# A change to a kernel

A Trainium2 kernel in Tile. Each change is traced through the code before it is run; then its result is given, and at the end why.

## The inputs

The reference program's inputs, by name, type and shape:

~~~text
L0_attn_x: float32 [4, 512, 256]
L0_attn_Wq_down: float32 [256, 48]
L0_attn_q_norm_w: float32 [48]
L0_attn_Wq_up: float32 [48, 2048]
L0_attn_Wq_rope: float32 [256, 1024]
L0_attn_Wkv_down: float32 [256, 64]
L0_attn_kv_norm_w: float32 [64]
L0_attn_Wk_up: float32 [64, 2048]
L0_attn_Wv_up: float32 [64, 2048]
L0_attn_Wk_rope: float32 [256, 1024]
L0_attn_Wout: float32 [2048, 256]
L0_ffn_gate_w: float32 [16, 256]
L0_ffn_W1: float32 [16, 176, 256]
L0_ffn_W2: float32 [16, 256, 176]
L0_ffn_W3: float32 [16, 176, 256]
L0_ffn_Ws1: float32 [352, 256]
L0_ffn_Ws2: float32 [256, 352]
L0_ffn_Ws3: float32 [352, 256]
L0_c: float32 [4, 256]
L0_wmod: float32 [256, 1536]
~~~

## The kernel

This version passes the check below. Parts that the changes do not touch are left out, as marked.

~~~python
from collections import deque
from contextlib import ExitStack
import numpy as np
import concourse.bass as bass
import concourse.tile as tile
from concourse import mybir
from concourse.bass import ts
from concourse.masks import make_identity
from concourse._compat import with_exitstack
F32 = mybir.dt.float32
I32 = mybir.dt.int32
AF = mybir.ActivationFunctionType
# ... lines 13 to 16 left out
P = 128
B, S, D = 4, 512, 256
NT = S // P
KD = D // P
H, HD, RD = 16, 128, 64
NPAIR = H // 2
DQ, DKV = 48, 64
E, I = 16, 176
NG, TOPG, TOPK = 4, 2, 4
SH = 2 * I
NB = B * NT
T = B * S
# ... lines 29 to 31 left out
CAP = T + P
XS = E * CAP + P
NTILE = (T * TOPK + E * (P - 1)) // P
EARLY = -((E * (P - 1) - (T - S) * TOPK) // P)
ROW = D + 2
# ... lines 37 to 46 left out
def adaln_block(ctx: ExitStack, tc: tile.TileContext, a: dict):
    nc = tc.nc
    const = ctx.enter_context(tc.tile_pool(name="const", bufs=1))
    ident = const.tile([P, P], F32, name="ident")
    make_identity(nc, ident)
    x = const.tile([P, B * NT, D], F32, name="x")
    gw = const.tile([P, KD, E], F32, name="gw")
    before = const.tile([P, E, E], F32, name="before")
    tri = const.tile([P, P], F32, name="tri")
    ones = const.tile([P, P], F32, name="ones")
    kth = const.tile([P, TOPK, E], F32, name="kth")
    first = const.tile([P, E], F32, name="first")
    number = const.tile([P, 1], F32, name="number")
    dest = const.tile([P, NB, TOPK], I32, name="dest")
    modT = const.tile([P, 4, B], F32, name="modT")
# ... lines 62 to 64 left out
    dram = ctx.enter_context(tc.tile_pool(name="dram", bufs=1, space=DRAM))
    xs = dram.tile([XS, ROW], F32, name="xs")
    ys = dram.tile([T * TOPK, D], F32, name="ys")
    modd = dram.tile([B, 4, D], F32, name="modd")
    h2d = dram.tile([B, P, KD, S], F32, name="h2d")
    tabs = [dram.tile([n, 2], I32, name=f"tab{i}") for i, n in enumerate((EARLY, NTILE - EARLY))]
    used = dram.tile([1, E], I32, name="used")
    rdd = dram.tile([B * NPAIR, 2 * NT, P], F32, name="rdd")
    fill = const.tile([P, ROW], F32, name="fill")
    taken = const.tile([P, E], F32, name="taken")
    psum = ctx.enter_context(tc.tile_pool(name="psum", bufs=2, space=PSUM))
    one = ctx.enter_context(tc.tile_pool(name="one", bufs=1))
    mw0 = ctx.enter_context(tc.tile_pool(name="mw0", bufs=MW[0]))
    x_dram = a["x"].rearrange("b (t p) d -> p (b t) d", p=P)
    out_dram = a["out"].rearrange("b (t p) d -> p (b t) d", p=P)
    def rsqrt(out, var, n):
        nc.gpsimd.tensor_tensor(out, var, half[:, 0:n], ALU.pow)
    def norm(pool, b, name, tag, out):
        st = pool.tile([P, NT, 6], F32, tag="st", name=f"st_{name}")
        mv = pool.tile([P, NT, 2], F32, tag="mv", name=f"mv_{name}")
# ... lines 85 to 91 stand in the diff
        rs = pool.tile([P, NT], F32, tag="rs", name=f"rs_{name}")
        rsqrt(rs, ve, NT)
        nb = pool.tile([P, NT], F32, tag="nb", name=f"nb_{name}")
        xn = pool.tile([P, NT, D], F32, tag=tag, name=f"xn_{name}")
        out.append(xn)
        yield
        nc.vector.scalar_tensor_tensor(nb, mv[:, :, 0], -1.0, rs, ALU.mult, ALU.mult)
        for t in range(NT):
            nc.scalar.activation(
                xn[:, t, :], x[:, b * NT + t, :], AF.Identity, bias=nb[:, t : t + 1], scale=rs[:, t : t + 1]
# ... lines 102 to 105 left out
    rows = {}
    def spread(b):
        rows[b] = one.tile([P, 3, D], F32, tag="rows", name=f"rows_{b}")
        nc.sync.dma_start(rows[b], modd[b : b + 1, 0:3, :].to_broadcast([P, 3, D]))
    def rank(name, s, n, out):
        r = one.tile([P, NT, n], F32, tag="rk", name=f"rk_{name}")
        out.append(r)
        for t in range(0, NT, 2):
            shape = [P, 2, n, n]
            sj = s[:, t : t + 2].unsqueeze(2).to_broadcast(shape)
            si = s[:, t : t + 2].unsqueeze(3).to_broadcast(shape)
# ... lines 117 to 132 stand in the diff
            nc.vector.tensor_reduce(r[:, t : t + 2], gr, AX.X, ALU.add)
            yield
    def route(b):
        xn = []
        yield from norm(one, b, f"f{b}", "xn", xn)
        xn = xn[0]
        h2T = one.tile([P, KD, S], F32, tag="h2T", name=f"h2T_{b}")
        engine = nc.gpsimd if b < B - 1 else nc.vector
        for t in range(NT):
            engine.tensor_tensor(xn[:, t, :], xn[:, t, :], rows[b][:, 2, :], ALU.mult)
# ... lines 143 to 148 stand in the diff
                nc.tensor.transpose(pt[:, ts(t, P)], xn[:, t, ts(k, P)], ident)
            yield
            nc.scalar.copy(h2T[:, k, :], pt)
        nc.sync.dma_start(h2d[b], h2T)
        yield
        pg = psum.tile([P, NT, E], F32, tag="st", bufs=4, name=f"pgate_{b}")
        for t in range(NT):
            for k in range(KD):
                nc.tensor.matmul(
                    pg[:, t, :], h2T[:, k, ts(t, P)], gw[:, k, :],
                    start=(k == 0), stop=(k == KD - 1),
                )
        yield
# ... lines 162 to 167 stand in the diff
            nc.scalar.activation(s, pg, AF.Sigmoid)
        yield
        gs = one.tile([P, NT, NG], F32, tag="gs", name=f"gs_{b}")
        nc.vector.tensor_reduce(gs, s.rearrange("p t (g e) -> p t g e", g=NG), AX.X, ALU.max)
        gm = []
        yield from rank(f"g{b}", gs, NG, gm)
        gm = gm[0]
        nc.vector.tensor_scalar(gm, gm, float(TOPG), None, ALU.is_lt)
        ms = one.tile([P, NT, E], F32, tag="ms", name=f"ms_{b}")
        nc.vector.tensor_tensor(
            ms.rearrange("p t (g e) -> p t g e", g=NG),
            s.rearrange("p t (g e) -> p t g e", g=NG),
            gm.unsqueeze(3).to_broadcast([P, NT, NG, E // NG]), ALU.mult,
# ... lines 181 to 183 left out
        r = r[0]
        sel = one.tile([P, NT, E], F32, tag="sel", name=f"sel_{b}")
        nc.vector.tensor_scalar(sel, r, float(TOPK), None, ALU.is_lt)
        upto = one.tile([P, NT + 1, E], F32, tag="upto", name=f"upto_{b}")
        nc.vector.tensor_copy(upto[:, 0, :], run)
        for t in range(NT):
            nc.vector.tensor_tensor(upto[:, t + 1, :], upto[:, t, :], sel[:, t, :], ALU.add)
# ... lines 191 to 199 stand in the diff
        nc.tensor.matmul(pp, ones, upto[:, 0:NT, :], start=False, stop=True)
        yield
        sv = one.tile([P, NT, 2, E], F32, tag="sv", name=f"sv_{b}")
        nc.vector.tensor_tensor(
            sv[:, :, 0, :], pp, first.unsqueeze(1).to_broadcast([P, NT, E]), ALU.add
        )
        nc.vector.tensor_tensor(sel, sel, s, ALU.mult)
        tot = one.tile([P, NT], F32, tag="tot", name=f"tot_{b}")
        nc.vector.tensor_reduce(tot, sel, AX.X, ALU.add)
        rt = one.tile([P, NT], F32, tag="rt", name=f"rt_{b}")
        nc.vector.reciprocal(rt, tot)
        nc.vector.tensor_tensor(
            sv[:, :, 1, :], sel, rt.unsqueeze(2).to_broadcast([P, NT, E]), ALU.mult
        )
        yield
        shape = [P, NT, TOPK, E]
        eq = one.tile(shape, F32, tag="eq", name=f"eqk_{b}")
        nc.vector.tensor_tensor(
# ... lines 218 to 224 stand in the diff
            nc.vector.tensor_tensor(
                m, eq, sv[:, :, i, :].unsqueeze(2).to_broadcast(shape), ALU.mult
            )
            nc.vector.tensor_reduce(sw[:, i], m, AX.X, ALU.add)
# ... lines 229 to 255 stand in the diff
    def schedule(late):
        n_tiles = NTILE - EARLY if late else EARLY
        pn = psum.tile([P, E], F32, tag="st", bufs=4, name=f"pn_{late}")
        nc.tensor.matmul(pn, ones, run, start=True, stop=True)
        yield
        def small(name, w, dt=F32):
            return one.tile([P, w], dt, tag=f"sch_{name}", name=f"{name}_{late}")
        v = nc.vector
        ni = small("ni", E, I32)
        if late:
            ui = small("ui", E, I32)
            v.tensor_tensor(ui, pn, first, ALU.add)
            nc.sync.dma_start(used, ui[0:1, :])
        v.tensor_scalar(ni, pn, float(P - 1) if late else 0.0, None, ALU.add)
# ... lines 270 to 272 left out
        if late:
            v.tensor_tensor(n, n, taken, ALU.subtract)
        m = one.tile([P, E, E], F32, tag="gr", name=f"m_{late}")
        v.tensor_tensor(m, before, n.unsqueeze(1).to_broadcast([P, E, E]), ALU.mult)
        yield
        starts = small("starts", E)
        v.tensor_reduce(starts, m, AX.X, ALU.add)
        ends = small("ends", E)
        v.tensor_tensor(ends, starts, n, ALU.add)
# ... lines 282 to 285 left out
        v.tensor_reduce(er[:, 0:1], done[:, 1:], AX.X, ALU.add)
# ... lines 287 to 289 left out
        if late:
            v.tensor_tensor(starts, starts, taken, ALU.subtract)
        else:
            v.tensor_scalar(taken, starts, -1.0, float(EARLY), ALU.mult, ALU.add)
            v.tensor_scalar(taken, taken, 0.0, None, ALU.max)
            v.tensor_tensor(taken, taken, n, ALU.min)
        v.tensor_tensor(its, its, starts, ALU.mult)
        past = small("past", 1)
        v.tensor_reduce(past, its, AX.X, ALU.add)
        yield
        v.tensor_tensor(past, number, past, ALU.subtract)
        v.tensor_scalar(past, past, float(P), None, ALU.mult)
        v.scalar_tensor_tensor(er[:, 1:2], er[:, 0:1], float(CAP), past, ALU.mult, ALU.add)
        v.tensor_scalar(er[:, 1:2], er[:, 1:2], float(E * CAP), None, ALU.min)
        v.tensor_scalar(er[:, 0:1], er[:, 0:1], float(E - 1), None, ALU.min)
        ei = small("ei", 2, I32)
        v.tensor_copy(ei, er)
        nc.sync.dma_start(tabs[late], ei[0:n_tiles, :])
    def pad(g):
        _, v = nc.values_load_multi_w_load_instructions(
            used[:, ts(g, NT)], engines=[mybir.EngineType.SP], min_val=0, max_val=E * CAP,
            skip_runtime_bounds_check_because="at most T tokens choose an expert",
        )
        for i, r in enumerate(v):
# ... lines 314 to 326 stand in the diff
        big = actx.enter_context(tc.tile_pool(name="big", bufs=2))
        tmp = actx.enter_context(tc.tile_pool(name="tmp", bufs=2))
        wdown = aw.tile([P, KD, DKV + DQ], F32, name="wdown")
        wqr = aw.tile([P, KD, H * RD], F32, name="wqr")
        wkr = aw.tile([P, KD, H * RD], F32, name="wkr")
        rope = aw.tile([P, 2, S], F32, name="rope")
        wqk = aw.tile([P, NPAIR, P], F32, name="wqk")
        cq = aw.tile([P, NT, P], F32, name="cq")
        wvo = aw.tile([P, NPAIR, D], F32, name="wvo")
        qn = aw.tile([DQ, 1], F32, name="qn")
        kvn = aw.tile([P, 1], F32, name="kvn")
        cT = aw.tile([P, KD, B], F32, name="cT")
        sc = aw.tile([P, KD, B], F32, name="sc")
        kb = [aw.tile([P, 2, S], F32, name=f"kb{i}") for i in range(2)]
        ckT = aw.tile([P, S], F32, name="ckT")
        wm = a["wmod"].rearrange("(k p) n -> p k n", p=P)
        room = tmp.tile([P, 4, KD, 2 * D], F32, tag="et", name="room", bufs=1)
# ... lines 344 to 350 stand in the diff
        nc.sync.dma_start(wmod[0], wm[:, :, 0 : 2 * D])
        nc.sync.dma_start(wdown, a["wdown"].rearrange("(k p) n -> p k n", p=P))
        nc.sync.dma_start(kvn, a["kvn"])
        nc.sync.dma_start(qn, a["qn"])
        nc.sync.dma_start(wqr, a["wqr"].rearrange("(k p) n -> p k n", p=P))
        nc.sync.dma_start(wq, a["wqT"].rearrange("(h p) r -> p h r", p=P))
# ... lines 357 to 363 stand in the diff
        nc.gpsimd.memset(cq, 0.0)
        def rest():
            for i in range(2):
                nc.sync.dma_start(wmod[1 + i], wm[:, :, (2 + 2 * i) * D : (4 + 2 * i) * D])
            for b in range(1, B):
                nc.sync.dma_start(x[:, ts(b, NT), :], x_dram[:, ts(b, NT), :])
            nc.sync.dma_start(gw, a["gw"].rearrange("(k p) n -> p k n", p=P))
            for t, n in ((before, "before"), (tri, "tri"), (ones, "ones"), (kth, "kth"), (first, "first"), (number, "number"), (dest, "dest")):
                nc.sync.dma_start(t, a[n])
        def modulate():
            nc.scalar.activation(sc, cT, AF.Silu)
            pm = psum.tile([P, 4, B], F32, tag="st", bufs=4, name="pm")
            for m in range(4):
                for k in range(KD):
                    nc.tensor.matmul(
                        pm[:, m, :], wmod[0][:, k, ts(m, P)], sc[:, k, :],
# ... lines 380 to 382 left out
            nc.vector.tensor_scalar(modT[:, 2:4, :], modT[:, 2:4, :], 1.0, None, ALU.add)
        def absorb():
            for g in range(2):
                pq = psum.tile([DQ, NPAIR, DKV], F32, tag="st", bufs=4, name=f"pwqk_{g}")
                for i in range(NPAIR):
                    nc.tensor.matmul(
                        pq[:, i, :], wq[:, g * NPAIR + i, :], wk[:, g * NPAIR + i, :],
                        start=True, stop=True,
                    )
                nc.vector.tensor_scalar(
                    wqk[0:DQ, ts(g, NPAIR // 2), :].rearrange("p j (i r) -> p (j i) r", i=2),
                    pq, qn, SCALE, ALU.mult, ALU.mult,
                )
        def gates():
            for g in range(NPAIR // 2):
                pv = psum.tile([P, 2, D], F32, tag="st", bufs=4, name=f"pwvo_{g}")
                for i in range(2):
# ... lines 400 to 406 stand in the diff
            mod = one.tile([B, 4, D], F32, tag="h2T", name="mod")
            for i in range(2):
                pg = psum.tile([B, 2, D], F32, tag="st", bufs=4, name=f"pg_{i}")
                for k in range(KD):
                    nc.tensor.matmul(
                        pg.rearrange("b i d -> b (i d)"), sc[:, k, :], wmod[1 + i][:, k, :],
                        start=(k == 0), stop=(k == KD - 1),
# ... lines 414 to 416 left out
            nc.vector.tensor_scalar(mod[:, 2], mod[:, 2], 1.0, None, ALU.add)
            for i in (0, 3):
                yield
                g = mod[:, i]
                sign = tmp.tile([B, D], F32, tag="sign", name=f"sign_{i}", bufs=1)
                nc.vector.tensor_scalar(sign, g, 0.0, 2.0, ALU.is_ge, ALU.mult)
                nc.vector.tensor_scalar(sign, sign, -1.0, None, ALU.add)
                nc.vector.tensor_tensor(g, g, sign, ALU.mult)
                nc.vector.scalar_tensor_tensor(g, g, 0.25, sign, ALU.max, ALU.mult)
            nc.sync.dma_start(modd, mod)
            nc.sync.dma_start(fill, a["fill"])
            nc.sync.dma_start(xs[E * CAP : XS, :], fill)
        st = {}
        def down(b):
            hT = big.tile([P, KD, S], F32, tag="hT", name=f"hT_{b}")
            d = st[b] = dict(hT=hT, qb={}, ctxT={})
            xn = []
            yield from norm(one, b, f"a{b}", "xn", xn)
            xn = xn[0]
            for k in range(KD):
                pt = psum.tile([P, S], F32, tag="st", bufs=4, name=f"pt_{b}_{k}")
                for t in range(NT):
                    nc.tensor.transpose(pt[:, ts(t, P)], xn[:, t, ts(k, P)], ident)
# ... lines 440 to 444 left out
            pd = psum.tile([P, NT, DKV + DQ], F32, tag="st", bufs=4, name=f"pd_{b}")
            for t in range(NT):
                for k in range(KD):
                    nc.tensor.matmul(
                        pd[:, t, :], hT[:, k, ts(t, P)], wdown[:, k, :],
                        start=(k == 0), stop=(k == KD - 1),
                    )
# ... lines 452 to 457 stand in the diff
            ss = one.tile([P, 2, NT], F32, tag="ss", name=f"ss_{b}")
            nc.vector.tensor_reduce(ss[:, 0, :], sq[:, :, 0:DKV], AX.X, ALU.add)
            nc.vector.tensor_reduce(ss[:, 1, :], sq[:, :, DKV:], AX.X, ALU.add)
            nc.vector.tensor_scalar(ss[:, 0, :], ss[:, 0, :], 1.0 / DKV, RMS_EPS, ALU.mult, ALU.add)
            nc.vector.tensor_scalar(ss[:, 1, :], ss[:, 1, :], 1.0 / DQ, RMS_EPS, ALU.mult, ALU.add)
            rr = one.tile([P, 2, NT], F32, tag="rr", name=f"rr_{b}")
            rsqrt(rr.rearrange("p c t -> p (c t)"), ss.rearrange("p c t -> p (c t)"), 2 * NT)
            yield
            ckv = d["ckv"] = big.tile([P, NT, 2, DKV], F32, tag="ckv", name=f"ckv_{b}")
            rk = rr[:, 0, :].unsqueeze(2).to_broadcast([P, NT, DKV])
            for i in range(2):
                nc.vector.tensor_tensor(ckv[:, :, i, :], cr[:, :, 0:DKV], rk, ALU.mult)
            yield
            pk = psum.tile([P, S], F32, tag="st", bufs=4, name=f"pk_{b}")
            for t in range(NT):
                nc.tensor.transpose(pk[:, ts(t, P)], ckv[:, t].rearrange("p i r -> p (i r)"), ident)
            nc.vector.tensor_tensor(
                cq[:, :, 0:DQ], cr[:, :, DKV:], rr[:, 1, :].unsqueeze(2).to_broadcast([P, NT, DQ]), ALU.mult
            )
            yield
            pc = psum.tile([P, S], F32, tag="st", bufs=4, name=f"pc_{b}")
            for t in range(NT):
                nc.tensor.transpose(pc[:, ts(t, P)], cq[:, t, :], ident)
            nc.scalar.activation(ckT, pk, AF.Copy, scale=kvn)
            yield
            cqT = d["cqT"] = big.tile([P, S], F32, tag="cqT", name=f"cqT_{b}")
            nc.scalar.copy(cqT, pc)
        def keys(i):
            for s in range(2):
                r = slice(s * 64, s * 64 + 64)
                nc.gpsimd.tensor_copy(kb[i][r, s, :], ckT[r, :])
        def turned(b, j, which):
            d = st[b]
            if which == "q":
                d["qb"][j] = big.tile([P, 2, S], F32, tag="qb", name=f"qb_{b}_{j}")
            w, dst = (wqr, d["qb"][j]) if which == "q" else (wkr, kb[j % 2])
            pp = psum.tile([P, S], F32, tag="proj", name=f"pp{which}_{b}_{j}")
            for k in range(KD):
# ... lines 496 to 522 stand in the diff
            nc.tensor.matmul(
                pc, st[b]["qb"][j][:, s, ts(t, P)], kb[j % 2][:, s, :], start=True, stop=True
            )
            return pc
        def soft(g, slot, pc):
            nm = tmp.tile([P, 1], F32, tag="nm", name=f"nm_{g}_{slot}", bufs=4)
            nc.vector.tensor_reduce(nm, pc, AX.X, ALU.max, negate=True)
            if slot == 0:
                den[g] = tmp.tile([P, 2 * NT], F32, tag="den", name=f"den_{g}", bufs=2)
                at[g] = tmp.tile([P, NT, 2, NT, NT, 32], F32, tag="a", name=f"a_{g}")
            if g < LASTP:
                e = tmp.tile([P, S], F32, tag="e", name=f"e_{g}_{slot}", bufs=4)
            else:
                e = at[g].rearrange("p l s h t j -> p (l s h t j)")[:, ts(slot, S)]
            nc.scalar.activation(e, pc, AF.Exp, bias=nm, accum_out=den[g][:, slot : slot + 1])
            es[g, slot] = e
            def after():
                s, t = divmod(slot, NT)
                if g == LASTP:
                    rd = tmp.tile([P, 1], F32, tag="rd1", name=f"rd_{g}_{slot}", bufs=4)
                    nc.vector.reciprocal(rd, den[g][:, slot : slot + 1])
                    nc.vector.tensor_scalar(e, e, rd, None, ALU.mult)
                    return
                nc.vector.transpose(
                    at[g][:, :, s, :, t, :].rearrange("p l h j -> p h l j"),
                    e.rearrange("p (h l j) -> p h l j", l=NT, j=32),
                )
                if slot == 2 * NT - 1:
                    move(g)
            return after
        def move(g):
            rd = tmp.tile([P, 2 * NT], F32, tag="rd", name=f"rd_{g}", bufs=2)
            nc.vector.reciprocal(rd, den[g])
            rds[g] = rd
            et[g] = tmp.tile([P, NT, 2, NT, P], F32, tag="et", name=f"et_{g}", bufs=1)
            for q in range(NT):
                for l in range(NT):
                    nc.sync.dma_start(
                        et[g][ts(l, 32), q].rearrange("p s h n -> p (s h n)"),
                        at[g][ts(q, 32), l].rearrange("p s h t j -> p (s h t j)"),
                    )
        def everywhere(g):
            pr = psum.tile([2 * NT, P], F32, tag="st", bufs=4, name=f"prd_{g}")
            nc.tensor.transpose(pr, rds[g], ident)
            rdT = tmp.tile([2 * NT, P], F32, tag="rdT", name=f"rdT_{g}", bufs=1)
            rdb[g] = tmp.tile([P, S], F32, tag="rdb", name=f"rdb_{g}", bufs=1)
            def after():
                nc.scalar.copy(rdT, pr)
                nc.sync.dma_start(rdd[g], rdT)
                for s in range(2):
                    nc.sync.dma_start(
                        rdb[g][ts(s, 64), :],
                        rdd[g, ts(s, NT), :].rearrange("t p -> (t p)").unsqueeze(0).to_broadcast([64, S]),
                    )
            return after
        def flip(g, s, k, vector):
            pt = psum.tile([P, S], F32, tag="st", bufs=4, name=f"ptr_{g}_{s}_{k}")
            for t in range(NT):
                nc.tensor.transpose(pt[:, ts(t, P)], es[g, s * NT + t][:, ts(k, P)], ident)
            if (s, k) == (0, 0):
                et[g] = tmp.tile([P, NT, 2, NT, P], F32, tag="et", name=f"et_{g}", bufs=1)
# ... lines 584 to 587 left out
            else:
                nc.scalar.copy(out, pt)
        def values(g):
            b, j = pairs[g]
            d = st[b]
            cx = psum.tile([P, S], F32, tag="proj", name=f"cx_{g}")
# ... lines 594 to 600 left out
            def after():
                ctxT = d["ctxT"][j] = big.tile([P, S], F32, tag="ctxT", name=f"ctxT_{g}")
                out = ctxT.rearrange("p (t q j) -> p q t j", q=NT, j=32)
                v = cx.rearrange("p (q t j) -> p q t j", q=NT, j=32)
                if g == LASTP:
                    nc.vector.tensor_copy(out, v)
                else:
                    nc.vector.tensor_tensor(
# ... lines 609 to 618 stand in the diff
                ]
                for po in d["po"]:
                    nc.tensor.matmul(
# ... lines 622 to 651 stand in the diff
                step(kind)
        first_down = down(0)
        for _ in range(5):
            next(first_down)
        modulate()
        nc.gpsimd.tensor_scalar(wqr, wqr, SCALE, None, ALU.mult)
        for _ in range(4):
            next(first_down)
        turned(0, 0, "q")()
        absorb()
        turned_k = turned(0, 0, "k")
        for _ in first_down:
# ... lines 664 to 670 stand in the diff
        LASTP = len(pairs) - 1
        den, at, es, et, rds, rdb = {}, {}, {}, {}, {}, {}
        then_do = []
        ahead = None
# ... lines 675 to 712 stand in the diff
            f()
        values(LASTP - 1)()
        step_all("route")
# ... lines 716 to 727 stand in the diff
        at = i - EARLY * late
        n = min(AHEAD, (NTILE - EARLY if late else EARLY) - at)
        _, v = nc.values_load_multi_w_load_instructions(
            tabs[late][at : at + n, :].rearrange("i c -> (i c)").unsqueeze(0),
            engines=[mybir.EngineType.SP], min_val=0, max_val=E * CAP,
            skip_runtime_bounds_check_because="both are clamped where they are computed",
        )
        for k in range(n):
            e = nc.s_assert_within(
                v[2 * k], 0, E - 1, skip_runtime_bounds_check_because="clamped where it is computed"
            )
            found[i + k] = e, v[2 * k + 1]
    def load(i):
        late = int(i >= EARLY)
# ... lines 742 to 746 left out
        nc.sync.dma_start(we, a["we"][bass.ds(e, 1)].rearrange("o p n -> p (o n)"))
        wl = pool.tile([I2, 2 * D], F32, tag="wl", name=f"wl_{i}")
        nc.sync.dma_start(wl, a["wl"][bass.ds(e, 1)].rearrange("o p n -> p (o n)"))
        xt = pool.tile([P, ROW], F32, tag="xt", name=f"xt_{i}")
        d = nc.sync.dma_start(xt, xs[bass.ds(r, P), :])
        if not late:
            tc.declare_no_dep(d.ins, group="late", reason="the last batch's rows come behind these")
            tc.add_to_no_dep_group("early", d.ins)
        return xt, we, wl
    def turn(xt, i):
        px = psum.tile([P, KD, P], F32, tag="st", bufs=4, name=f"px_{i}")
        for k in range(KD):
            nc.tensor.transpose(px[:, k, :], xt[:, ts(k, P)], ident)
# ... lines 760 to 762 left out
    def hidden(i, xT, we):
# ... lines 764 to 771 left out
        nc.vector.tensor_tensor(g, g, ph[:, I:], ALU.mult)
        return g
    def back(i, g):
        pg = psum.tile([I2, 2, P], F32, tag="st", bufs=4, name=f"pgT_{i}")
        for f in range(2):
            nc.tensor.transpose(pg[:, f, :], g[:, ts(f, I2)], ident)
        gT = mt.tile([I2, 2, P], F32, tag="gT", name=f"gT_{i}")
        nc.scalar.copy(gT, pg)
        return gT
    def output(i, gT, xt, we, wl):
        py = psum.tile([P, D], F32, tag=f"po{i % 2}", bufs=1, name=f"py_{i}")
        for f in range(2):
            nc.tensor.matmul(py, gT[:, f, :], wl[:, ts(f, D)], start=(f == 0), stop=(f == 1))
        y = mt.tile([P, D], F32, tag="y", name=f"y_{i}", bufs=12)
        nc.scalar.activation(y, py, AF.Copy, scale=xt[:, D : D + 1])
        s = nc.gpsimd.indirect_dma_start(
            out=ys[:, :],
            out_offset=bass.IndirectOffsetOnAxis(ap=xt[:, D + 1 : D + 2].bitcast(I32), axis=0),
            in_=y, in_offset=None, bounds_check=T * TOPK - 1, oob_is_err=False,
        )
        tc.declare_no_dep(s.ins, group="out", reason="each row is written once")
        tc.add_to_no_dep_group("out", s.ins)
    loaded, turned, g = {}, {}, {}
    ws13 = mt.tile([P, KD, 2 * SH], F32, name="ws13", bufs=1)
    ws2 = mt.tile([P, NFS, D], F32, name="ws2", bufs=1)
    gb = mt.tile([P, B, D], F32, name="gb", bufs=1)
    h2T = []
    late_rows = [mt.tile([P, TOPK, ROW], F32, tag=f"h{t}", name=f"hl_{t}", bufs=1) for t in range(NT)]
    last = route(B - 1)
    for i in range(-2, NTILE):
        if i + 2 < NTILE:
            loaded[i + 2] = load(i + 2)
            turned[i + 2] = turn(loaded[i + 2][0], i + 2)
        if i >= 0:
            gT = back(i, g.pop(i))
        if 0 <= i + 1 < NTILE:
            g[i + 1] = hidden(i + 1, turned.pop(i + 1), loaded[i + 1][1])
        if i >= 0:
            output(i, gT, *loaded.pop(i))
# ... lines 811 to 816 stand in the diff
                ws2[:, 0 : NFS - 1, :], a["ws2"][0 : (NFS - 1) * P, :].rearrange("(f p) d -> p f d", p=P)
            )
            nc.sync.dma_start(ws2[0:LASTS, NFS - 1, :], a["ws2"][(NFS - 1) * P : SH, :])
            nc.sync.dma_start(gb, modd[:, 3, :].unsqueeze(0).to_broadcast([P, B, D]))
            for b in range(B):
                h2T.append(mt.tile([P, KD, S], F32, tag=f"h{b}", name=f"h2_{b}", bufs=1))
                nc.sync.dma_start(h2T[b], h2d[b])
    order.close()
    def combine(t):
        yt = mt.tile([P, TOPK, D], F32, tag="yt", name=f"yt_{t}", bufs=4)
        nc.sync.dma_start(
            yt, ys[t * P * TOPK : (t + 1) * P * TOPK, :].rearrange("(p k) d -> p k d", k=TOPK)
        )
        nc.vector.tensor_tensor(yt[:, 0:2, :], yt[:, 0:2, :], yt[:, 2:4, :], ALU.add)
        nc.gpsimd.tensor_tensor(yt[:, 0, :], yt[:, 0, :], yt[:, 1, :], ALU.add)
        nc.vector.tensor_tensor(yt[:, 0, :], yt[:, 0, :], gb[:, t // NT, :], ALU.mult)
        nc.gpsimd.tensor_tensor(x[:, t, :], x[:, t, :], yt[:, 0, :], ALU.add)
    def shared(b):
        gs = []
        for f in range(NFS):
            m = P if f < NFS - 1 else LASTS
            p = [psum.tile([P, S], F32, tag=("st", "proj")[i], bufs=(4, 2)[i], name=f"ps{i}_{b}_{f}") for i in range(2)]
# ... lines 839 to 844 left out
            g = mt.tile([P, S], F32, tag="sg", name=f"sg_{b}_{f}", bufs=6)
            nc.scalar.activation(g[0:m, :], p[0][0:m, :], AF.Silu)
            nc.vector.tensor_tensor(g[0:m, :], g[0:m, :], p[1][0:m, :], ALU.mult)
            gs.append(g)
        for t in range(NT):
            pz = psum.tile([P, D], F32, tag="st", bufs=4, name=f"pz_{b}_{t}")
            for f in range(NFS):
                m = P if f < NFS - 1 else LASTS
                nc.tensor.matmul(
                    pz, gs[f][0:m, ts(t, P)], ws2[0:m, f, :], start=(f == 0), stop=(f == NFS - 1)
                )
            z = mt.tile([P, D], F32, tag="z", name=f"z_{b}_{t}", bufs=4)
            nc.vector.tensor_tensor(z, pz, gb[:, b, :], ALU.mult)
            nc.vector.tensor_tensor(z, z, x[:, b * NT + t, :], ALU.add)
            nc.sync.dma_start(out_dram[:, b * NT + t, :], z)
    for b in range(B):
# ... lines 861 to 863 left out
def _rope_tables():
    f32 = np.float32
    freqs = f32(1.0) / f32(THETA) ** (np.arange(0, RD, 2, dtype=f32) / f32(RD))
    ang = np.outer(np.arange(S, dtype=f32), freqs.astype(f32)).astype(f32).astype(np.float64)
    cos = np.repeat(np.cos(ang).T, 2, axis=0)
    sin = np.repeat(np.sin(ang).T, 2, axis=0)
    sin[1::2] *= -1.0
    both = np.stack([np.tile(cos, (2, 1)), np.tile(sin, (2, 1))], axis=1)
    return np.ascontiguousarray(both.astype(f32))
def kernel(**inputs):
# ... lines 874 to 876 left out
    def swap_pairs(w):
        return w.reshape(D, NPAIR, 2, RD)[:, :, ::-1].reshape(D, H * RD)
    w13 = np.concatenate([v["L0_ffn_W1"], v["L0_ffn_W3"]], axis=1).transpose(0, 2, 1)
    w2 = v["L0_ffn_W2"].transpose(0, 2, 1)
    fill = np.zeros((P, ROW), np.float32)
    fill[:, D + 1] = np.full(P, NOWHERE, np.int32).view(np.float32)
    token = np.arange(T, dtype=np.int32).reshape(NB, P).T
# ... lines 884 to 924 left out
~~~

## The check

Each version is built for the chip and then run in the instruction-level simulator with its race detector on. The run must end, and the outputs must be finite and agree with the reference within bounds. A version can fail by a data race, a semaphore race, a deadlock, NaN or inf, wrong values, a read of memory that it has not written, or a refusal by the build. The simulator fills memory that was never written with NaN and refuses most reads of bytes that still belong to an earlier tile. Tile gives a tile its slot at its first write; tiles of one tag take their slots in the order in which the code first writes them, while other ready work may be reordered; a deadlock over slots is found when the kernel is built.

## Change 1, to the kernel above

~~~diff
--- before.py
+++ after.py
@@ -85,7 +85,7 @@
         for t in range(NT):
             nc.vector.bn_stats(st[:, t, :], x[:, b * NT + t, :])
             nc.vector.bn_aggr(mv[:, t, :], st[:, t, :])
-            if t % 2:
+            if t == 1:
                 yield
         ve = pool.tile([P, NT], F32, tag="ve", name=f"ve_{name}")
         nc.vector.tensor_scalar(ve, mv[:, :, 1], LN_EPS, None, ALU.add)
@@ -117,16 +117,12 @@
             gr = one.tile(shape, F32, tag="gr", name=f"gr_{name}_{t}")
             eq = one.tile(shape, F32, tag="eq", name=f"eq_{name}_{t}")
             nc.vector.tensor_tensor(gr, sj, si, ALU.is_gt)
-            if n > NG:
-                yield
             nc.vector.tensor_tensor(eq, sj, si, ALU.is_equal)
             if n > NG:
                 yield
             nc.vector.tensor_tensor(
                 eq, eq, before[:, 0:n, 0:n].unsqueeze(1).to_broadcast(shape), ALU.mult
             )
-            if n > NG:
-                yield
             nc.vector.tensor_tensor(gr, gr, eq, ALU.add)
             if n > NG:
                 yield
@@ -143,6 +139,7 @@
             engine.tensor_tensor(xn[:, t, :], xn[:, t, :], rows[b][:, 1, :], ALU.add)
             if b == B - 1 or t % 2:
                 yield
+        yield
         for k in range(KD):
             pt = psum.tile([P, S], F32, tag="st", bufs=4, name=f"pf_{b}_{k}")
             for t in range(NT):
@@ -162,6 +159,7 @@
         s = one.tile([P, NT, E], F32, tag="s", name=f"s_{b}")
         if b < B - 1:
             nc.scalar.activation(s, pg, AF.Exp, scale=-1.0)
+            yield
             nc.vector.tensor_scalar(s, s, 1.0, None, ALU.add)
             nc.vector.reciprocal(s, s)
         else:
@@ -191,9 +189,6 @@
         nc.vector.tensor_copy(run, upto[:, NT, :])
         if b == B - 1:
             yield from schedule(1)
-            for g in range(E // NT):
-                yield
-                pad(g)
         yield
         pp = psum.tile([P, NT, E], F32, tag="st", bufs=4, name=f"ppos_{b}")
         nc.tensor.matmul(pp, tri, sel, start=True, stop=False)
@@ -218,7 +213,6 @@
             eq, r.unsqueeze(2).to_broadcast(shape), kth.unsqueeze(1).to_broadcast(shape),
             ALU.is_equal,
         )
-        yield
         sw = one.tile([P, 2, NT, TOPK], F32, tag="sw", name=f"sw_{b}")
         for i in range(2):
             m = one.tile(shape, F32, tag="gr", name=f"mk_{b}_{i}")
@@ -229,27 +223,29 @@
             yield
         si = one.tile([P, NT, TOPK], I32, tag="si", name=f"si_{b}", bufs=2)
         nc.vector.tensor_copy(si, sw[:, 0])
+        yield
         for t in range(NT):
-            if b < B - 1:
-                h = one.tile([P, TOPK, ROW], F32, tag="hr", name=f"hr_{b}_{t}")
-            else:
-                h = late_rows[t]
-            nc.scalar.copy(h[:, :, 0:D], xn[:, t, :].unsqueeze(1).to_broadcast([P, TOPK, D]))
-            nc.vector.tensor_copy(h[:, :, D], sw[:, 1, t, :])
-            nc.vector.tensor_copy(h[:, :, D + 1].bitcast(I32), dest[:, b * NT + t, :])
-            for k in range(TOPK):
-                i = nc.gpsimd.indirect_dma_start(
-                    out=xs[:, :],
-                    out_offset=bass.IndirectOffsetOnAxis(ap=si[:, t, k : k + 1], axis=0),
-                    in_=h[:, k, :], in_offset=None, bounds_check=XS - 1, oob_is_err=False,
-                )
-                tc.declare_no_dep(i.ins, group="scatter", reason="each row is written once")
-                tc.add_to_no_dep_group("scatter", i.ins)
-                tc.declare_no_dep(i.ins, group="pad", reason="those rows are no token's")
-                if b == B - 1:
-                    tc.add_to_no_dep_group("late", i.ins)
-            yield
-            if b < B - 1:
+            for k2 in range(0, TOPK, 2):
+                if b < B - 1:
+                    h = one.tile([P, 2, ROW], F32, tag="hr", name=f"hr_{b}_{t}_{k2}", bufs=2)
+                else:
+                    h = late_rows[t][:, k2 : k2 + 2, :]
+                nc.scalar.copy(h[:, :, 0:D], xn[:, t, :].unsqueeze(1).to_broadcast([P, 2, D]))
+                nc.vector.tensor_copy(h[:, :, D], sw[:, 1, t, k2 : k2 + 2])
+                nc.vector.tensor_copy(h[:, :, D + 1].bitcast(I32), dest[:, b * NT + t, k2 : k2 + 2])
+                yield "scatter"
+                for k in range(2):
+                    n = (b * NT + t) * TOPK + k2 + k
+                    track = (n % E * CAP + (1 + n // E) * P) * ROW
+                    to = xs[0:P, :]
+                    to = bass.AP(to.tensor, to.offset, to.ap, dep_tracking_offset=track)
+                    i = nc.gpsimd.indirect_dma_start(
+                        out=to,
+                        out_offset=bass.IndirectOffsetOnAxis(ap=si[:, t, k2 + k : k2 + k + 1], axis=0),
+                        in_=h[:, k, :], in_offset=None, bounds_check=XS - 1, oob_is_err=False,
+                    )
+                    if b == B - 1:
+                        tc.add_to_no_dep_group("late", i.ins)
                 yield
         if b == B - 2:
             yield from schedule(0)
@@ -314,13 +310,11 @@
             to = xs[bass.ds(r, P - 1), :]
             to = bass.AP(to.tensor, to.offset, to.ap, dep_tracking_offset=(NT * g + i) * CAP * ROW)
             d = nc.sync.dma_start(to, fill[0 : P - 1, :])
-            tc.declare_no_dep(d.ins, group="scatter", reason="these rows are no token's")
             tc.declare_no_dep(d.ins, group="early", reason="early tiles hold tokens alone")
-            tc.add_to_no_dep_group("pad", d.ins)
             tc.add_to_no_dep_group("late", d.ins)
     order = ExitStack()
     order.enter_context(
-        tc.manual_schedule(engines={getattr(mybir.EngineType, e) for e in ("PE", "DVE", "Activation", "SP")})
+        tc.manual_schedule(engines={getattr(mybir.EngineType, e) for e in ("PE", "DVE", "Activation", "Pool", "SP")})
     )
     with ExitStack() as actx:
         aw = actx.enter_context(tc.tile_pool(name="aw", bufs=1))
@@ -344,7 +338,7 @@
         wmod = [room[:, i] for i in range(3)]
         wk = room[:, 3].rearrange("p k n -> p (k n)").rearrange("p (h r) -> p h r", r=DKV)
         wq = one.tile([P, H, DQ], F32, tag="h2T", name="wq")
-        wv = one.tile([P, H, DKV], F32, tag="hr", name="wv")
+        wv = [one.tile([P, H // 2, DKV], F32, tag="hr", name=f"wv{i}", bufs=2) for i in range(2)]
         wo = tmp.tile([P, H, D], F32, tag="a", name="wo")
         nc.sync.dma_start(cT, a["cT"].rearrange("(k p) b -> p k b", p=P))
         nc.sync.dma_start(x[:, 0:NT, :], x_dram[:, 0:NT, :])
@@ -357,7 +351,9 @@
         nc.sync.dma_start(wk, a["wkT"].rearrange("(h p) r -> p h r", p=P))
         nc.sync.dma_start(rope, a["rope"])
         nc.sync.dma_start(wkr, a["wkr"].rearrange("(k p) n -> p k n", p=P))
-        nc.sync.dma_start(wv, a["wvT"].rearrange("(h p) r -> p h r", p=P))
+        wvT = a["wvT"].rearrange("(h p) r -> p h r", p=P)
+        for i in range(2):
+            nc.sync.dma_start(wv[i], wvT[:, ts(i, H // 2), :])
         nc.sync.dma_start(wo, a["wo"].rearrange("(h p) d -> p h d", p=P))
         nc.vector.memset(run, 0.0)
         nc.gpsimd.memset(wqk, 0.0)
@@ -400,7 +396,7 @@
                     for s in range(2):
                         h = 4 * g + 2 * i + s
                         nc.tensor.matmul(
-                            pv[s * 64 : (s + 1) * 64, i, :], wv[:, h, :], wo[:, h, :], start=True, stop=True,
+                            pv[s * 64 : (s + 1) * 64, i, :], wv[h // NPAIR][:, h % NPAIR, :], wo[:, h, :], start=True, stop=True,
                         )
                 yield
                 nc.vector.tensor_scalar(wvo[:, ts(g, 2), :], pv, kvn, None, ALU.mult)
@@ -452,6 +448,7 @@
             yield
             cr = one.tile([P, NT, DKV + DQ], F32, tag="cr", name=f"cr_{b}")
             nc.scalar.copy(cr, pd)
+            yield
             sq = one.tile([P, NT, DKV + DQ], F32, tag="sq", name=f"sq_{b}")
             nc.vector.tensor_tensor(sq, cr, cr, ALU.mult)
             yield
@@ -496,27 +493,25 @@
                 nc.tensor.matmul(
                     pp, w[:, k, ts(j, P)], d["hT"][:, k, :], start=(k == 0), stop=(k == KD - 1)
                 )
+            t0 = tmp.tile([P, S], F32, tag="t0", name=f"t0{which}_{b}_{j}", bufs=1)
+            nc.scalar.copy(t0, pp)
             def after():
-                t0 = tmp.tile([P, S], F32, tag="t0", name=f"t0{which}_{b}_{j}", bufs=1)
-                nc.scalar.copy(t0, pp)
                 t1 = tmp.tile([P, S], F32, tag="t1", name=f"t1{which}_{b}_{j}", bufs=1)
                 nc.gpsimd.tensor_tensor(t1, t0, rope[:, 0, :], ALU.mult)
                 t2 = tmp.tile([P, S], F32, tag="t2", name=f"t2{which}_{b}_{j}", bufs=1)
                 nc.vector.tensor_tensor(t2, pp, rope[:, 1, :], ALU.mult)
-                t3 = tmp.tile([P, S], F32, tag="t3", name=f"t3{which}_{b}_{j}", bufs=1)
+                t3 = tmp.tile([P, S], F32, tag="t3", name=f"t3{which}_{b}_{j}")
                 nc.vector.stream_shuffle(t3, t2, SWAP)
+                nc.gpsimd.tensor_tensor(dst[64:128, 0, :], t1[64:128, :], t3[64:128, :], ALU.add)
                 nc.gpsimd.tensor_tensor(dst[0:64, 1, :], t1[0:64, :], t3[0:64, :], ALU.add)
-                nc.gpsimd.tensor_tensor(dst[64:128, 0, :], t1[64:128, :], t3[64:128, :], ALU.add)
             return after
         def absorbed(b, j):
             d = st[b]
             qb = d["qb"][j]
             pa = psum.tile([P, S], F32, tag="proj", name=f"pa_{b}_{j}")
             nc.tensor.matmul(pa, wqk[:, j, :], d["cqT"], start=True, stop=True)
-            def after():
-                nc.scalar.copy(qb[0:64, 0, :], pa[0:64, :])
-                nc.scalar.copy(qb[64:128, 1, :], pa[64:128, :])
-            return after
+            nc.scalar.copy(qb[0:64, 0, :], pa[0:64, :])
+            nc.scalar.copy(qb[64:128, 1, :], pa[64:128, :])
         def score(b, j, slot):
             s, t = divmod(slot, NT)
             pc = psum.tile([P, S], F32, tag="st", bufs=4, name=f"psc_{b}_{j}_{slot}")
@@ -609,10 +604,10 @@
                         out, v, rdb[g].rearrange("p (t q j) -> p q t j", q=NT, j=32), ALU.mult
                     )
             return after
-        def project(g, ts2):
+        def project(g, t):
             b, j = pairs[g]
             d = st[b]
-            if j == 0 and 0 in ts2:
+            if (j, t) == (0, 0):
                 d["po"] = [
                     psum.tile([P, 2, D], F32, tag=f"po{t2}", bufs=1, name=f"po_{b}_{t2}")
                     for t2 in range(NT // 2)
@@ -622,30 +617,30 @@
                         po.rearrange("p t d -> p (t d)"), wqk[64:65, 0, :],
                         wqk[64:65, 0:NT, :].rearrange("p j r -> p (j r)"), start=True, stop=False,
                     )
-            for t2 in ts2:
-                for t in (2 * t2, 2 * t2 + 1):
-                    nc.tensor.matmul(
-                        d["po"][t2][:, t % 2, :], d["ctxT"][j][:, ts(t, P)], wvo[:, j, :],
-                        start=False, stop=(j == NPAIR - 1 and t % 2 == 1),
-                    )
-            def after():
-                for t2 in ts2:
-                    if j == NPAIR - 1:
-                        o = one.tile([P, 2, D], F32, tag=("o", "sq")[t2], name=f"o_{b}_{t2}")
-                        nc.vector.tensor_tensor(
-                            o, d["po"][t2], rows[b][:, 0, :].unsqueeze(1).to_broadcast([P, 2, D]), ALU.mult
-                        )
-                        xs = x[:, b * NT + 2 * t2 : b * NT + 2 * t2 + 2, :]
-                        nc.gpsimd.tensor_tensor(xs, xs, o, ALU.add)
-            return after
+            t2 = t // 2
+            nc.tensor.matmul(
+                d["po"][t2][:, t % 2, :], d["ctxT"][j][:, ts(t, P)], wvo[:, j, :],
+                start=False, stop=(j == NPAIR - 1 and t % 2 == 1),
+            )
+            if j == NPAIR - 1 and t % 2:
+                o = one.tile([P, 2, D], F32, tag=("gr", "eq")[t2], name=f"o_{b}_{t2}")
+                nc.vector.tensor_tensor(
+                    o, d["po"][t2], rows[b][:, 0, :].unsqueeze(1).to_broadcast([P, 2, D]), ALU.mult
+                )
+                xb = x[:, b * NT + 2 * t2 : b * NT + 2 * t2 + 2, :]
+                nc.gpsimd.tensor_tensor(xb, xb, o, ALU.add)
         steps = {"down": deque(), "route": deque()}
-        def step(kind):
+        held = {}
+        def step(kind, free=True):
             q = steps[kind]
             while q:
+                if held.get(kind) and not free:
+                    return
                 try:
-                    next(q[0])
+                    held[kind] = next(q[0])
                     return
                 except StopIteration:
+                    held[kind] = None
                     q.popleft()
         def step_all(kind):
             while steps[kind]:
@@ -664,7 +659,7 @@
             pass
         turned_k()
         keys(0)
-        absorbed(0, 0)()
+        absorbed(0, 0)
         rest()
         steps["route"].append(gates())
         pairs = [(b, j) for b in range(B) for j in range(NPAIR)]
@@ -675,38 +670,42 @@
         for g, (b, j) in enumerate(pairs):
             then = pairs[g + 1] if g < LASTP else None
             for slot in range(2 * NT):
-                if (j, slot) == (0, 0) and b + 1 < B:
+                if (j, slot) == (2 if b == 0 else 0, 0) and b + 1 < B:
                     steps["down"].append(down(b + 1))
-                if (j, slot) == (2, 0) and b:
+                if (j, slot) == (2, 1) and b:
                     steps["route"].append(route(b - 1))
                 if (j, slot) == (6, 0):
                     spread(b)
                 todo, then_do = then_do, []
                 pc = ahead or score(b, j, slot)
                 ahead = None
-                then_do.append(soft(g, slot, pc))
+                turn = soft(g, slot, pc)
                 for f in todo:
                     f()
+                then_do.append(turn)
                 if slot == 0 and g > 1:
                     ahead = score(b, j, 1)
                     then_do.append(values(g - 2))
-                if slot == 0 and g > 0:
-                    then_do.append(everywhere(g - 1))
-                if slot == 1 and j == 0:
-                    keys(1)
-                if slot == 1 and j == NPAIR - 1 and then:
-                    keys(0)
-                if slot in (5, 6) and g > 1:
-                    then_do.append(project(g - 2, (slot - 5,)))
+                if slot == 1:
+                    if g:
+                        then_do.append(everywhere(g - 1))
+                    if j == 0:
+                        keys(1)
+                    if j == NPAIR - 1 and then:
+                        keys(0)
                 if then is not None:
+                    if slot == 1:
+                        then_do.insert(0, turned(*then, "k"))
                     if slot == 2:
-                        then_do.append(turned(*then, "q"))
+                        then_do.insert(0, turned(*then, "q"))
                     if slot == 3:
-                        then_do.append(turned(*then, "k"))
-                    if slot == 4:
-                        then_do.append(absorbed(*then))
-                for _ in range(2 if g == 0 else 1):
-                    step("down" if steps["down"] and (g or slot > 3) else "route")
+                        absorbed(*then)
+                if slot >= NT and g > 1:
+                    project(g - 2, slot - NT)
+                if steps["down"]:
+                    step("down")
+                else:
+                    step("route", slot not in (1, 2, 3))
             if j == NPAIR - 2:
                 step_all("down")
         for f in then_do:
@@ -716,12 +715,16 @@
         for k in range(NT):
             for s in range(2):
                 flip(LASTP, s, k, s == 1)
-            if k == 1:
-                project(LASTP - 1, (0, 1))()
+            project(LASTP - 1, k)
         values(LASTP)()
-        project(LASTP, (0, 1))()
+        for t in range(NT):
+            project(LASTP, t)
     mw = ctx.enter_context(tc.tile_pool(name="mw", bufs=MW[1]))
     mt = ctx.enter_context(tc.tile_pool(name="mt", bufs=2))
+    order.close()
+    order.enter_context(
+        tc.manual_schedule(engines={getattr(mybir.EngineType, e) for e in ("PE", "DVE", "Activation", "SP")})
+    )
     found = {}
     def look_up(i):
         late = int(i >= EARLY)
@@ -811,6 +814,8 @@
         if i >= 0:
             for _ in range(ROUTE_STEPS):
                 next(last, None)
+        if EARLY - 8 <= i < EARLY - 8 + E // NT:
+            pad(i - EARLY + 8)
         if i == EARLY + sum(MW):
             nc.sync.dma_start(ws13, a["ws13"].rearrange("(k p) n -> p k n", p=P))
             nc.sync.dma_start(
~~~

### Trace

1. The hunks, in order.
- `norm`: the yield moves to `t == 1` only.
- `rank`: two yields removed.
- `route`: yields added after the `xn` loop and after the `Exp`; the `pad(g)` loop removed; one yield removed before `sw`.
- Scatter: `h` (tag `hr`) becomes [P, 2, ROW] with bufs=2. `out` becomes `xs[0:P, :]` with `dep_tracking_offset=track`. The "scatter" and "pad" declarations are removed.
- `pad`: loses its "scatter" and "pad" lines. Pool joins the first manual schedule.
- `wv` is split into two `hr` tiles, loaded by two DMAs and indexed `wv[h // NPAIR][:, h % NPAIR, :]`.
- `down`: one yield added.
- `turned`: the `t0` copy is issued at once; `t3` takes the pool's bufs=2; the two adds swap.
- `absorbed`: the copies are issued at once.
- `project`: one `t` per call; `o` uses tags `gr`/`eq`.
- `step`: holds after a "scatter" yield.
- Main loop: new slots for `down`, `route`, `turned`, `absorbed`, `project`.
- Tail: `project` per `k`; the manual schedule is reopened without Pool.
- Expert loop: `pad` is called from it.

2. Constants. T = 2048, CAP = 2176, XS = 34944, ROW = 258. NTILE = (8192 + 2032) // 128 = 79. EARLY = -((2032 - 6144) // 128) = 33.

3. `wv`. The shape [P, 8, 64] is 2048 B per partition; `hr` [P, 2, 258] is 2064 B, so two tiles take 4128 B before padding, the same as the old single [P, 4, 258]. `gates` is queued first on "route", so its reads come before `hr_0_0_0` is written.

4. `turned` and `absorbed` on tag `proj` (two slots). Per pair: slot 0 allocates `cx`; slot 1 runs its `after`, then allocates `ppk`; slot 2 runs `after` k, then allocates `ppq`; slot 3 runs `after` q, then allocates `pa`. Each new tile reuses a slot whose readers are already issued. For `t0` (bufs=1), `t0k` is read at slot 2's `todo` before `t0q` is written. `qb[j]` is allocated at slot 2, before `absorbed` at slot 3. For then = (b, 1), `keys(1)` at slot 1 precedes the k add at slot 2. `kb[(j+1) % 2]` was last read by pair g-1. The order holds throughout.

5. `project(g - 2, slot - NT)` runs at slots 4..7, and `ctxT` is written by the `values` `after` at slot 1. t = 0 opens both `po` banks at j = 0, and `stop` falls on t = 1 and 3. `project(b, 7)` runs at (b+1, j=1), and `route(b)` is appended at (b+1, 2, 1), so `x` is updated first. `o` in `gr`/`eq` is [P, 2, 256], and for b > 0 those tags' earlier tiles belong to `route(b-1)`, whose reads of them are already issued.

6. Step counts. A pair has 8 slots. `down(1)` starts at j = 2 and is drained at the latest by `step_all("down")` at the end of j = 6, before `turned((1,0), "k")` at j = 7. `route(0)` starts at (1, 2, 1) with about 47 slots left. Its printed yields number roughly 45, 16 of them in the scatter, and holds cost up to three slots. If it runs into `down(2)`, tag `xn` (bufs=1) would be rewritten before the remaining `xn` copies and the build would deadlock. Lines 181 to 183 are left out, so the count cannot be closed; this stays a possibility.

7. Scatter tracking. n runs 0..63, and track is row `n % 16 * 2176 + (1 + n // 16) * 128`. n = 0 gives row 128, n = 16 gives row 256, and n = 63 gives 32640 + 512 = 33152, ending at 33280 < 34944. The 64 ranges are disjoint, so scatters remain unordered among themselves, and their real rows are distinct. `pad` tracks rows e·2176 .. +126, below every scatter range, so the removed declarations are replaced by disjoint ranges. Do the loads wait? `xs[bass.ds(r, P), :]` has r up to E·CAP and no tracking offset, so its range spans all these rows. Early loads skip only the group "late", which is unchanged.

8. Does the indirect DMA reach beyond 128 rows? The destination access pattern now names rows 0..127 while `bounds_check=XS - 1` admits indices up to `XS - 1`. The Trainium skill does not say whether an indirect destination may be narrower than its index range. The offset is 0 and the row step is ROW as before, so addresses are unchanged if it is accepted. This point is open.

9. The moved `pad`. It runs at i = 25, 26, 27, 28 for g = 0..3. It reads `used`, which `schedule(1)` writes in `nc.sync.dma_start(used, ui[0:1, :])` after its first yield. In `route(3)` that write is reached after these yields: `norm` 2 in print, `xn` loop 4, added 1, transposes 2, `h2d` 1, `pg` 1, sigmoid 1, group rank 2, expert rank about 6, `schedule` 1. That is about 21 steps. With i = 0..25 the loop gives 26·ROUTE_STEPS steps before `pad(0)`, at least 26, so `used` is written first.

10. Do the pads precede the late loads? The first late load is `load(33)`, issued at i = 31, after pad(3) at i = 28. The pad rows start at `used` = first + total count, past every token row. Early loads declared no dependence on them, as before. The late loads are not exempt and their range covers the pad ranges.

11. Do the late scatters precede `load(33)`? `route(3)` needs about 21 + 7 (rest of `schedule`) + 6 + 16 = about 50 steps, against 31·ROUTE_STEPS by i = 30. The old version needed a similar count: more rank yields and four pad yields, but 4 scatter yields instead of 16. The net change for b = 3 is -1 (norm), -4 (rank), +1, -4 (pads), -1, +1, +12, which is +4. The value of ROUTE_STEPS is left out. With 1 the passing code could not have finished its roughly 46 steps in 31 trips, so it is at least 2, giving 62 steps against 50. This closes.

12. `late_rows[t][:, k2 : k2 + 2, :]`: each half is fully written (D columns, column D, column D+1) before its two scatters. The `h{t}` tags are reused by `h2T` at i = EARLY + sum(MW), after the scatters are issued.

13. Space. `t3` gains 2 KiB, `eq` grows from 1 KiB·2 at most to 2 KiB unchanged, and tag `o` (2 KiB) disappears. The net growth is near zero.

14. Pool in manual order. `rsqrt`, `keys`, the adds and the scatters all follow their producers in issue order, so a single program order contains no cycle apart from slot reuse, traced in steps 3 to 6.

15. Weighing. No fault is certain. The open risks are the narrowed scatter destination (step 8) and the `xn` overlap (step 6). The riskiest new access is `pad` reading `used`, closed by `if EARLY - 8 <= i` coming after about 21 route steps. The forecast is a pass.

Verdict before the run: it passes the check (chance of passing: 62 in 100).

### Result

The version read memory that it had not written, or went out of bounds.

~~~text
IndexError: indirect indices [2176, 2178, 2179, 2180, 2181, 2186, 2187, 2190, 2197, 2200, 2201, 4352, 4354, 4355, 4358, 6531, 6533, 6537, 6539, 6543, 6544, 6547, 6556, 6559, 6560, 8706, 8711, 8716, 8717, 8720, 10881, 10890, 10892, 10894, 10899, 10900, 10903, 10904, 10905, 10908, 10909, 10915, 13057, 13061, 13066, 13067, 13069, 15233, 15243, 15244, 15252, 17409, 17414, 17432, 17433, 17438, 19584, 19589, 19591, 19595, 19600, 19604, 19609, 19610, 19613, 19616, 19618, 19619, 21762, 21765, 21766, 21767, 21768, 21774, 21778, 21785, 23938, 23943, 23959, 23963, 26116, 26117, 26118, 26130, 26137, 26143, 28290, 28292, 28300, 28304, 28306, 28310, 28311, 28323, 30466, 30468, 30469, 30473, 30477, 30478, 30479, 30481, 30482, 30487, 30488, 30489, 32646, 32654, 32661, 32662, 32667, 32668, 32670, 32676, 32679, 32682, 32683, 32688, 32689, 32692] address outside the 33024-element indirect tensor and the bo
~~~

## Trying a fix

Step 8 left this point open; the run decides it. The message sizes the indirect tensor at 33024 elements, which is 128 * 258, the size of `xs[0:P, :]` in the scatter. The printed indices, from 2176 to 32692, are row numbers from `si`, all at least P = 128, so their addresses lie outside that view. `bounds_check=XS - 1` admits them; the message is cut after "the bo". The line at fault is `to = xs[0:P, :]`. A repair can name all of `xs`. A full view cannot keep `track`: 64 ranges of XS rows would overlap and pass the tensor's end. The scatters then need their "scatter" and "pad" declarations again, and `pad` its two matching lines. The pad DMA's own 127-row view is direct and holds all it writes.

~~~diff
--- before.py
+++ after.py
@@ -236,13 +236,12 @@
                 yield "scatter"
                 for k in range(2):
-                    n = (b * NT + t) * TOPK + k2 + k
-                    track = (n % E * CAP + (1 + n // E) * P) * ROW
-                    to = xs[0:P, :]
-                    to = bass.AP(to.tensor, to.offset, to.ap, dep_tracking_offset=track)
                     i = nc.gpsimd.indirect_dma_start(
-                        out=to,
+                        out=xs[:, :],
                         out_offset=bass.IndirectOffsetOnAxis(ap=si[:, t, k2 + k : k2 + k + 1], axis=0),
                         in_=h[:, k, :], in_offset=None, bounds_check=XS - 1, oob_is_err=False,
                     )
+                    tc.declare_no_dep(i.ins, group="scatter", reason="each row is written once")
+                    tc.add_to_no_dep_group("scatter", i.ins)
+                    tc.declare_no_dep(i.ins, group="pad", reason="those rows are no token's")
                     if b == B - 1:
                         tc.add_to_no_dep_group("late", i.ins)
@@ -311,5 +310,7 @@
             to = bass.AP(to.tensor, to.offset, to.ap, dep_tracking_offset=(NT * g + i) * CAP * ROW)
             d = nc.sync.dma_start(to, fill[0 : P - 1, :])
+            tc.declare_no_dep(d.ins, group="scatter", reason="these rows are no token's")
             tc.declare_no_dep(d.ins, group="early", reason="early tiles hold tokens alone")
+            tc.add_to_no_dep_group("pad", d.ins)
             tc.add_to_no_dep_group("late", d.ins)
     order = ExitStack()
~~~

The view now holds all 34944 rows, so every index up to XS - 1 fits, and the declarations are those of the version that passes. Late loads still wait for scatters and pads. The build went through before, and no tile changes size. The remaining risk is a fault that the first scatter hid: the moved `pad`, the split `h` tiles or the new Pool order. These look sound, so a pass is likely. Chance of passing: 80 in 100.

The patched version passed the check.

The run confirms that a view of all of `xs` closes the indexing fault and that no second fault hid behind it in the simulator; the patched version was not run on a chip. It cures the fault and gives up the disjoint tracking ranges, while Pool in the first schedule, the split `h` and the moved `pad` stay. The patch restores five group lines, three at the scatter and two in `pad`. They bear on the order of the DMAs and not on the indexing, and no run tested them apart from the view. No other indirect write needs mending.

## Why change 1 failed

An index that `bounds_check` admits must address inside the access pattern given as `out`; the rule comes from the message. `dep_tracking_offset=track` does not widen that pattern. Before the change the same `si` and bound were safe because `out=xs[:, :]` covers all XS rows.

The rows addressed lie inside the allocation of `xs`; harm on a chip is unsettled (not run).

The trace in hindsight. Step 8 stood on the fault and left it: "addresses are unchanged if it is accepted. This point is open." The bound allows 34944 rows against 128 in the view, and expert 1 starts at CAP = 2176, so the scatter leaves the view on any schedule. The other indirect write pairs the whole `ys[:, :]` with `bounds_check=T * TOPK - 1`. Step 15 listed an open risk, but said "No fault is certain" and named `pad` reading `used` as the riskiest new access.

Step 6 names the wrong rival: `down(2)` is queued at (1, 0, 0), before `route(0)`, so the overlap would be with `down(3)`. Its "roughly 45" printed yields recount to 41 for `route(0)`, and holds can cost up to three slots in each pair that the scatter spans, not three in all. Step 11's 7 for the rest of `schedule` is not in print: only two further yields are. The deadlock did not arise: the failing version built, and the patched version keeps the same stepping and passed. Step 13 is garbled: `eq` is 2048 B before and after. Step 7's claim that loads span the tracked ranges was assumed, and the patched version no longer uses those ranges for scatters.

To carry over. When a change narrows the `out` access pattern of an indirect DMA, compare its row count with `bounds_check` and with the largest index computed. An index that the bound admits and the view lacks is an out-of-bounds access to the simulator, whatever `dep_tracking_offset` says.
